# A change to a kernel

A Trainium2 kernel in raw Bass. Each change is traced through the code before it is run; then its result is given, and at the end why.

## The inputs

From the reference program:

~~~python
kernel_name = 'mk_vit_tower_d1_tok_img256_r4_f80869'
~~~

The reference program's inputs, by name, type and shape:

~~~text
x: float32 [16, 1, 224, 224]
L0_tok_W: float32 [64, 64]
L0_tok_b: float32 [64]
L0_attn_W_ih: float32 [64, 64]
L0_attn_W_hh: float32 [64, 64]
L0_attn_b_ih: float32 [64]
L0_attn_b_hh: float32 [64]
L0_ffn_gate_w: float32 [64, 16]
L0_ffn_gate_b: float32 [16]
L0_ffn_w1: float32 [16, 64, 128]
L0_ffn_b1: float32 [16, 128]
L0_ffn_w2: float32 [16, 128, 64]
L0_ffn_b2: float32 [16, 64]
L0_ffn_gamma: float32 [64]
L0_ffn_beta: float32 [64]
~~~

## The kernel

This version passes the check below. Parts that the changes do not touch are left out, as marked.

~~~python
import concourse.bass as bass
from concourse import mybir
from contextlib import ExitStack
def vit_tower_kernel(nc, x_in, tok, cell_w, cell_b, gate_w, gate_b,
                     w1, b1, w2, b2, gamma, beta, out):
    f32 = mybir.dt.float32
    f32r = mybir.dt.float32r
    i32 = mybir.dt.int32
    ALU = mybir.AluOpType
    ACT = mybir.ActivationFunctionType
    X = mybir.AxisListType.X
    D = cell_w.shape[2]
    STEPS = out.shape[0]
    P = out.shape[1]
    TILES = out.shape[2]
    TOK = P * TILES
    HALF = TOK // 2
    E = w1.shape[1]
    Q = E // 2
    F = w1.shape[2]
    K_IN = tok.shape[1] - 1
    PAIRS = (TILES + 1) // 2
    EVEN = 2 * PAIRS
    FIRST = P * PAIRS
    REST = TOK - FIRST
    W = D + 1 + E
    EPS = 1e-5
    FAR = -1.0e30
    RING = 4
    LANES = 3
    PARTS = 4
    assert 2 * D == 128 and K_IN == D and PAIRS * W <= 512 and F == 128 and FIRST <= 512 and HALF <= 512 and EVEN * D <= 512
    assert Q % RING == 0 and (STEPS - 4) % 2 == 0
    gates_dram = nc.dram_tensor("gates_dram", (STEPS, E, EVEN * P), f32)
    h2_dram = nc.dram_tensor("h2_dram", (STEPS, P, TILES, W), f32)
    ctx = ExitStack()
    with ctx:
        def sb(name, shape, dt=f32):
            return ctx.enter_context(nc.sbuf_tensor(name, shape, dt))
        def ps(name, banks):
            return ctx.enter_context(nc.psum_tensor(name, [128, 512 * banks], f32))
        def sem(name):
            return ctx.enter_context(nc.semaphore(name))
        tokt = sb("tokt", [D, K_IN + 1])
        tokw = sb("tokw", [2 * D, W])
        tokb = sb("tokb", [P, W])
        cell = sb("cell", [2 * D, 2, D])
        rbias = sb("rbias", [2 * D, 2])
        rb = sb("rb", [2 * D, 1])
        w1f = sb("w1f", [2 * D, E, F])
# ... lines 51 to 83 left out
        gt = sb("gt", [2 * E, FIRST])
# ... lines 85 to 92 left out
        pZ = [ps(f"pZ{i}", 2) for i in range(2)]
        pO = ps("pO", 2)
        pA = ps("pA", 1)
        pB = ps("pB", 1)
        class Chain:
            def __init__(self, name, stages):
                self.sem, self.stages = sem(name), stages.split()
            def wait(self, eng, step, stage):
                eng.wait_ge(self.sem, step * len(self.stages) + self.stages.index(stage) + 1)
        EMBED = Chain("embed_stage", "square var rstd")
        TURN = Chain("turn_stage", "norm turned xn1t_odd xn1t")
        STATE = Chain("state_stage", "pre hid_odd hid hid_turned h2_even h2")
        MIX = Chain("mix_stage", "square var rstd x2 hi lo turned_a turned_b xt_a xt_b")
        GATE = Chain("gate_stage", "scaled biased max1 hit1 ranked1 first1 best1 without "
                                   "max2 hit2 ranked2 first2 best2 diff exp den p1 p2 g1 g2 gates turned gt")
        CLOSE = Chain("close_stage", "turned center_a center square var rstd norm gamma out")
        LAST = Chain("last_close_stage", "turned center square var rstd norm out_a out_b")
        def at(t, steady, first=None):
            return first if first is not None and known(t, 1) else steady
        embed_loaded = sem("embed_weights_loaded")
        cell_loaded = sem("cell_weights_loaded")
        gate_loaded = sem("w1_and_gate_weights_loaded")
        experts_loaded = sem("expert_weights_loaded")
        xload = [sem(f"x_loaded_{i}") for i in range(2)]
        consts = sem("constants_set")
        rb_set = sem("rb_set")
# ... lines 119 to 125 left out
        h1_kept = sem("h1_kept")
        h2_stored = sem("h2_stored")
        h2_loaded = sem("h2_loaded")
        h2b_set = sem("h2b_set")
        gamma_applied = sem("last_gamma_applied")
        gt_stored = sem("gates_stored")
        spread_in = [sem(f"spread_loaded_{i}") for i in range(PARTS)]
        w2_summed = sem("w2_summed")
        w2_centred = sem("w2_centred")
        b2_turned = sem("b2_centred_by_pe")
        b2_centred = sem("b2_centred")
        z_ready = sem("z_ready")
        h_ready = sem("h_ready")
# ... lines 139 to 141 left out
        stored = sem("out_stored")
        def halves(tensor):
            return tensor[:, :].rearrange("p (b c) -> p b c", b=2)[:, :, 0:HALF]
        def tiles_of(bank):
            return bank[0:P, 0:TILES * D].rearrange("p (i d) -> p i d", d=D)
        def wide_tiles(bank, n, base=0):
            return bank[0:P, base:base + n * W].rearrange("p (i w) -> p i w", w=W)
        some_tiles = (slice(0, TILES, 2), slice(1, TILES, 2))
        wide = (wide_tiles(pA, PAIRS), wide_tiles(pB, TILES - PAIRS))
        wide_z = (wide_tiles(pZ[0], PAIRS), wide_tiles(pZ[0], TILES - PAIRS, 512))
        w1_parts = (slice(0, Q), slice(Q, E))
        def embedded_in(s):
            return wide_z if s in (1, 2) else wide
        def xn1_turned_in(s):
            return pZ[1] if s == 1 else pA
        def over_d(ap):
            return ap.unsqueeze(2).to_broadcast([P, TILES, D])
        def over_e(ap):
            return ap.unsqueeze(2).to_broadcast([P, TILES, E])
        def over_tiles(ap, n):
            return ap.unsqueeze(1).to_broadcast([P, TILES, n])
        def known(value, bound):
            return isinstance(value, int) and value < bound
        def run(eng, body):
            body(0, 0, experts=True, gate=True, mix=True, embed=True)
            for t in range(1, STEPS - 3, 2):
                body(t, 1, experts=True, gate=True, mix=True, embed=True, close=True)
                body(t + 1, 0, experts=True, gate=True, mix=True, embed=True, close=True)
            body(STEPS - 3, 1, experts=True, gate=True, mix=True, close=True)
            body(STEPS - 2, 0, experts=True, gate=True, close=True)
            body(STEPS - 1, 1, experts=True, close=True)
        LAST_PARTS = (slice(0, PAIRS), slice(PAIRS, TILES))
# ... lines 174 to 180 left out
        CELL_LOADED = 16 * len(cell_loads)
        GATE_LOADED = 16 * len(gate_loads)
        EXPERTS_LOADED = 16 * len(expert_loads)
# ... lines 184 to 186 left out
        FOLD_SET, EPS_SET, STATE_SET = 4, 6, 8
        RANK_SET, IDENT_SET = len(fills) + 3, len(fills) + 4
        @block.sync
        def _(sp):
            def load_x(s):
                if not known(s, 2):
                    sp.wait_ge(h1_made, s - 2 + 1)
                for k, (first, n) in enumerate(((0, FIRST), (FIRST, REST))):
                    sp.dma_start(xcur[s % 2][k * D:(k + 1) * D, 0:n],
                                 x_in[:, bass.ds(s * TOK + first, n)]).then_inc(xload[s % 2], 16)
            def keep_h2(s):
                STATE.wait(sp, s, "h2")
                sp.dma_start(h2_dram[bass.ds(s, 1), :, :, :].rearrange("s p i d -> (s p) i d"),
                             h2[:, :, :]).then_inc(h2_stored, 16)
            def fetch_h2(s):
                sp.wait_ge(h2_stored, 16 * s + 16)
                sp.dma_start(h2c[:, :, :], h2_dram[bass.ds(s, 1), :, :, :].rearrange("s p i d -> (s p) i d"))\
                    .then_inc(h2_loaded, 16)
            def spread_gates(s, par):
                GATE.wait(sp, s, "gt")
                rows = gates_dram[bass.ds(s, 1), :, :].rearrange("s e (i c) -> (s e) i c", i=PAIRS)
                for k in range(2):
                    n = TILES // 2 + 1 - k
                    sp.dma_start(rows[:, 0:n, k * P:(k + 1) * P],
                                 gt[k * E:(k + 1) * E, 0:n * P].rearrange("e (i p) -> e i p", p=P))\
                        .then_inc(gt_stored, 16)
                sp.wait_ge(gt_stored, 32 * s + 32)
                if not known(s, 2):
                    sp.wait_ge(p_ready, (s - 1) * 2 * Q)
                for part in range(PARTS):
                    for k in range(2):
                        q0, n = part * (Q // PARTS), Q // PARTS
                        src = gates_dram[bass.ds(s, 1), :, 0:TOK].rearrange("s (q k) n -> k s q n", k=2)[k]
                        sp.dma_start(spread[par][k * D:(k + 1) * D, q0:q0 + n, :],
                                     src[:, q0:q0 + n, :].to_broadcast([D, n, TOK])).then_inc(spread_in[part], 16)
            def store(s):
                CLOSE.wait(sp, s, "out")
                sp.dma_start(out[bass.ds(s, 1), :, :, :].rearrange("s p i d -> (s p) i d"), yo[:, :, :])\
                    .then_inc(stored, 16)
            def body(t, par, experts=False, gate=False, mix=False, embed=False, close=False):
                if embed and known(t + 4, STEPS):
                    load_x(t + 4)
# ... lines 229 to 240 left out
            for dst, src in embed_loads:
                sp.dma_start(dst, src).then_inc(embed_loaded, 16)
            for dst, src in cell_loads:
                sp.dma_start(dst, src).then_inc(cell_loaded, 16)
            load_x(1)
            for dst, src in gate_loads:
                sp.dma_start(dst, src).then_inc(gate_loaded, 16)
            load_x(2)
            load_x(3)
            for dst, src in expert_loads:
                sp.dma_start(dst, src).then_inc(experts_loaded, 16)
            keep_h2(0)
            spread_gates(0, 0)
# ... lines 254 to 280 left out
            def rstd(chain, s, lane):
                chain.wait(pool, s, "var")
                if chain is EMBED and not known(s, 1):
                    TURN.wait(pool, s - 1, "norm")
                nc.gpsimd.tensor_tensor(inv_std[:, lane, :], var[:, lane, :], nhalf[:, :], ALU.pow)\
                    .then_inc(chain.sem, 1)
            def bias_h1(s, par):
                pool.wait_ge(h1_kept, 2 * s + 2)
                nc.gpsimd.tensor_tensor(h1[par][:, :, :], h1[par][:, :, :], over_tiles(tokb[:, :], W), ALU.add)\
                    .then_inc(h1_biased, 1)
            def add_beta(s):
                pool.wait_ge(experts_loaded, EXPERTS_LOADED)
                pool.wait_ge(h2_loaded, 16 * s + 16)
                nc.gpsimd.tensor_tensor(h2b[:, :, :], h2c[:, :, 0:D], over_tiles(bet[:, :], D), ALU.add)\
                    .then_inc(h2b_set, 1)
                pool.wait_ge(h2b_set, 2 * s + 1)
                nc.gpsimd.tensor_tensor(h2b[:, :, :], h2b[:, :, :], h2c[:, :, D:D + 1].to_broadcast([P, TILES, D]),
                                        ALU.add).then_inc(h2b_set, 1)
            def close_out(s):
                CLOSE.wait(pool, s, "norm")
                nc.gpsimd.tensor_tensor(yn[:, :, :], yn[:, :, :], over_tiles(gam[:, :], D), ALU.mult)\
                    .then_inc(CLOSE.sem, 1)
                CLOSE.wait(pool, s, "gamma")
                pool.wait_ge(h2b_set, 2 * s + 2)
                pool.wait_ge(stored, 16 * s + 16)
                nc.gpsimd.tensor_tensor(yo[:, :, :], yn[:, :, :], h2b[:, :, :], ALU.add).then_inc(CLOSE.sem, 1)
# ... lines 307 to 327 left out
        def _(act):
            def keep_h1(s, par):
                act.wait_ge(h1_made, s + 1)
                if not known(s, 2):
                    STATE.wait(act, s - 2, "h2")
                for some, fresh in zip(some_tiles, wide):
                    nc.scalar.activation(h1[par][:, some, :], fresh, ACT.Copy).then_inc(h1_kept, 1)
            def keep_xt(s, par):
                MIX.wait(act, s, "turned_b")
                if not known(s, 2):
                    act.wait_ge(summed, (s - 2) * Q + 1)
                nc.scalar.activation(xt[par][:, 0:FIRST], pA[:, 0:FIRST], ACT.Copy).then_inc(MIX.sem, 1)
                nc.scalar.activation(xt[par][:, FIRST:TOK], pB[:, 0:REST], ACT.Copy).then_inc(MIX.sem, 1)
            def square(chain, s, stage, lane, centred):
                chain.wait(act, s, stage)
                nc.scalar.activation(sq[:, lane, :, 0:D], centred, ACT.Square, scale=D ** -0.5).then_inc(chain.sem, 1)
            def square_h1(s, par):
                if known(s, 3):
                    act.wait_ge(h1_kept, 2 * s + 2)
                else:
                    act.wait_ge(h1_biased, s - 2)
                if not known(s, 1):
                    EMBED.wait(act, s - 1, "rstd")
                nc.scalar.activation(sq[:, 0, :, 0:D], h1[par][:, :, 0:D], ACT.Square, scale=D ** -0.5)\
                    .then_inc(EMBED.sem, 1)
            def close_norm(s):
                CLOSE.wait(act, s, "rstd")
                for i in range(TILES):
                    last = nc.scalar.activation(yn[:, i, :], cen[:, i, :], ACT.Copy, scale=inv_std[:, 2, i:i + 1])
                last.then_inc(CLOSE.sem, 1)
            def keep_xn1t(s):
                turned = xn1_turned_in(s)
                TURN.wait(act, s, "turned")
                if not known(s, 1):
                    STATE.wait(act, s - 1, "pre")
                if known(s, 1):
                    act.wait_ge(consts, STATE_SET)
                nc.scalar.activation(state[D:2 * D, 1, 0:REST], turned[D:2 * D, 0:REST], ACT.Copy).then_inc(TURN.sem, 1)
                nc.scalar.activation(state[0:D, 0, :], turned[0:D, 0:FIRST], ACT.Copy).then_inc(TURN.sem, 1)
            def new_hidden(s):
                STATE.wait(act, s, "pre")
                nc.scalar.activation(state[0:D, 1, 0:REST], pA[0:D, 0:REST], ACT.Tanh, bias=rb[0:D, 0:1])\
                    .then_inc(STATE.sem, 1)
                nc.scalar.activation(state[D:2 * D, 0, :], pA[D:2 * D, 0:FIRST], ACT.Tanh, bias=rb[D:2 * D, 0:1])\
                    .then_inc(STATE.sem, 1)
            def high_part(s):
                MIX.wait(act, s, "x2")
                nc.scalar.activation(x2hl[:, :, 0, :], x2[:, :, :], ACT.Copy).then_inc(MIX.sem, 1)
            def exp_gap(s):
                GATE.wait(act, s, "diff")
                nc.scalar.activation(tv[:, 5, :], tv[:, 4, :], ACT.Exp).then_inc(GATE.sem, 1)
            def keep_gt(s):
                GATE.wait(act, s, "turned")
                if not known(s, 1):
                    act.wait_ge(gt_stored, 32 * s)
                nc.scalar.activation(gt[:, :], pB[0:2 * E, 0:FIRST], ACT.Copy).then_inc(GATE.sem, 1)
            def square_h2(s):
                STATE.wait(act, s, "h2")
                nc.scalar.activation(sq[:, 1, :, 0:D], h2[:, :, 0:D], ACT.Square, scale=D ** -0.5).then_inc(MIX.sem, 1)
            def w1_high_part(k):
                act.wait_ge(gate_loaded, GATE_LOADED)
                some = w1_parts[k]
                nc.scalar.activation(w1hi[:, some, :], w1f[:, some, :], ACT.Copy).then_inc(w1_high, 1)
            def relu(t, u):
                n = t * E + u
                act.wait_ge(z_ready, n + 1)
                if known(n, 1):
                    act.wait_ge(experts_loaded, EXPERTS_LOADED)
                if not known(n, RING):
                    act.wait_ge(y_ready, t * E + 2 * (u // 2) - RING + 2)
                nc.scalar.activation(hexp[u % RING][:, :].rearrange("p (b c) -> p b c", b=2),
                                     halves(pZ[u % 2]), ACT.Relu, bias=b1c[:, u:u + 1]).then_inc(h_ready, 1)
            def body(t, par, experts=False, gate=False, mix=False, embed=False, close=False):
                for u in range(E):
                    if experts and not (known(t, 1) and u < 2):
                        relu(t, u)
                    if gate and u == at(t, 1, first=5):
                        keep_xt(t + 1, 1 - par)
                    if embed and u == at(t, 9, first=11):
                        keep_h1(t + 3, 1 - par)
                    if mix and u == 3:
                        keep_xn1t(t + 2)
                    if mix and u == at(t, 5, first=7):
                        new_hidden(t + 2)
                    if gate and u == at(t, 6, first=8):
                        exp_gap(t + 1)
                    if gate and u == at(t, 11, first=13):
                        keep_gt(t + 1)
                    if mix and u == at(t, 9, first=11):
                        square_h2(t + 2)
                    if close and u == 13:
                        square(CLOSE, t - 1, "center", 2, cen[:, :, :])
                    if embed and u == 13:
                        square_h1(t + 3, 1 - par)
                    if known(t, 1) and u == 2:
                        high_part(t + 1)
                    if mix and u == 15:
                        high_part(t + 2)
                    if close and u == 15:
                        close_norm(t - 1)
            act.wait_ge(weights_made, 1)
            nc.scalar.activation(fold[:, D + 1:W], pA[:, 0:E], ACT.Copy).then_inc(weights_made, 1)
            act.wait_ge(weights_made, 3)
            nc.scalar.activation(tokw[:, :], pB[:, 0:W], ACT.Copy).then_inc(weights_made, 1)
            square_h1(0, 0)
            square_h1(1, 1)
            w1_high_part(0)
            keep_xn1t(0)
            w1_high_part(1)
            act.wait_ge(rb_set, 1)
            new_hidden(0)
            keep_xn1t(1)
            square_h2(0)
            new_hidden(1)
            high_part(0)
            act.wait_ge(b2_turned, 1)
            nc.scalar.activation(b2c[:, :], pO[:, 0:Q], ACT.Copy).then_inc(b2_centred, 1)
            square_h1(2, 0)
            keep_xt(0, 0)
            exp_gap(0)
            keep_gt(0)
            relu(0, 0)
            relu(0, 1)
            square_h2(1)
            run(act, body)
            CLOSE.wait(act, STEPS - 2, "norm")
            LAST.wait(act, 0, "turned")
            nc.scalar.activation(cen[:, :, :], tiles_of(pA), ACT.Copy).then_inc(LAST.sem, 1)
            square(LAST, 0, "center", 2, cen[:, :, :])
        @block.vector
        def _(dve):
            def norm_var(chain, s, lane):
                chain.wait(dve, s, "square")
                nc.vector.tensor_reduce(var[:, lane, :], sq[:, lane, :, :], X, ALU.add).then_inc(chain.sem, 1)
            def norm_scale(chain, s, lane, dst, centred):
                chain.wait(dve, s, "rstd")
                nc.vector.tensor_tensor(dst, centred, over_d(inv_std[:, lane, :]), ALU.mult)\
                    .then_inc(chain.sem, 1)
            def scale_h1(s, par):
                EMBED.wait(dve, s, "rstd")
                if not known(s, 1):
                    TURN.wait(dve, s - 1, "xn1t")
                nc.vector.tensor_tensor(xn1[:, :, :], h1[par][:, :, 0:D], over_d(inv_std[:, 0, :]), ALU.mult)\
                    .then_inc(TURN.sem, 1)
            def keep_h1(s, par):
                dve.wait_ge(h1_made, s + 1)
                if not known(s, 2):
                    STATE.wait(dve, s - 2, "h2")
                for some, n, fresh in zip(some_tiles, (PAIRS, TILES - PAIRS), embedded_in(s)):
                    nc.vector.tensor_tensor(h1[par][:, some, :], fresh, tokb[:, :].unsqueeze(1).to_broadcast([P, n, W]),
                                            ALU.add).then_inc(h1_kept, 1)
            def add_state(s, par):
                STATE.wait(dve, s, "hid_turned")
                if not known(s, 1):
                    dve.wait_ge(h2_stored, 16 * s)
                for some, fresh in zip(some_tiles, wide):
                    nc.vector.tensor_tensor(h2[:, some, :], fresh, h1[par][:, some, :], ALU.add).then_inc(STATE.sem, 1)
            def close_center(s):
                CLOSE.wait(dve, s, "turned")
                for bank, some, n in ((pA, slice(0, PAIRS), PAIRS), (pB, slice(PAIRS, TILES), TILES - PAIRS)):
                    nc.vector.tensor_reduce(cen[:, some, :], bank[0:P, 0:n * 2 * D].rearrange("p (i k d) -> p i d k", k=2, d=D),
                                            X, ALU.add).then_inc(CLOSE.sem, 1)
            def low_part(s):
                MIX.wait(dve, s, "hi")
                nc.vector.tensor_tensor(x2hl[:, :, 1, :], x2[:, :, :], x2hl[:, :, 0, :].bitcast(f32),
                                        ALU.subtract).then_inc(MIX.sem, 1)
            def w1_low_part(k):
                dve.wait_ge(w1_high, k + 1)
                some = w1_parts[k]
                nc.vector.tensor_tensor(w1lo[:, some, :], w1f[:, some, :], w1hi[:, some, :].bitcast(f32), ALU.subtract)\
                    .then_inc(w1_low, 1)
            def bias_logits(s):
                MIX.wait(dve, s, "rstd")
                nc.vector.tensor_tensor(lg[:, :, :], h2[:, :, D + 1:W], over_e(inv_std[:, 1, :]), ALU.mult)\
                    .then_inc(GATE.sem, 1)
                GATE.wait(dve, s, "scaled")
                nc.vector.tensor_tensor(lg[:, :, :], lg[:, :, :], over_tiles(gbias[:, :], E), ALU.add)\
                    .then_inc(GATE.sem, 1)
            def find(s, k):
# ... lines 507 to 515 left out
                nc.vector.tensor_reduce(mark, hit[:, :, :], X, ALU.max).then_inc(GATE.sem, 1)
                GATE.wait(dve, s, f"first{k + 1}")
                nc.vector.tensor_tensor(one[:, :, :], hit[:, :, :], over_e(mark), ALU.is_equal).then_inc(GATE.sem, 1)
            def find_first(s):
                find(s, 0)
                GATE.wait(dve, s, "best1")
                nc.vector.scalar_tensor_tensor(out=lg[:, :, :], in0=best[0][:, :, :], scalar=FAR, in1=lg[:, :, :],
                                               op0=ALU.mult, op1=ALU.add).then_inc(GATE.sem, 1)
            def find_second(s):
                find(s, 1)
                nc.vector.tensor_tensor(tv[:, 4, :], tv[:, 1, :], tv[:, 0, :], ALU.subtract).then_inc(GATE.sem, 1)
            def gate_weights(s):
                GATE.wait(dve, s, "exp")
                nc.vector.tensor_scalar(tv[:, 6, :], tv[:, 5, :], 1.0, None, ALU.add).then_inc(GATE.sem, 1)
                GATE.wait(dve, s, "den")
                nc.vector.reciprocal(tv[:, 7, :], tv[:, 6, :]).then_inc(GATE.sem, 1)
                GATE.wait(dve, s, "p1")
                nc.vector.tensor_tensor(tv[:, 8, :], tv[:, 5, :], tv[:, 7, :], ALU.mult).then_inc(GATE.sem, 1)
                GATE.wait(dve, s, "p2")
                nc.vector.tensor_tensor(best[0][:, :, :], best[0][:, :, :], over_e(tv[:, 7, :]), ALU.mult)\
                    .then_inc(GATE.sem, 1)
                nc.vector.tensor_tensor(best[1][:, :, :], best[1][:, :, :], over_e(tv[:, 8, :]), ALU.mult)\
                    .then_inc(GATE.sem, 1)
                GATE.wait(dve, s, "g2")
                nc.vector.tensor_tensor(gates[:, 0:TILES, :], best[0][:, :, :], best[1][:, :, :], ALU.add)\
                    .then_inc(GATE.sem, 1)
            def product(step, q, par):
                n = step * Q + q
                if known(n, 1):
                    dve.wait_ge(b2_centred, 1)
                if q % (Q // PARTS) == 0:
                    dve.wait_ge(spread_in[q // (Q // PARTS)], (step + 1) * 2 * 16)
                if not known(n, RING):
                    dve.wait_ge(summed, n - RING + 1)
                for b in range(2):
                    dve.wait_ge(y_ready, 2 * n + b + 1)
                    nc.vector.scalar_tensor_tensor(
                        out=prod[q % RING][:, b * HALF:(b + 1) * HALF], in0=halves(pO)[:, b, :],
                        scalar=b2c[:, q:q + 1], in1=spread[par][:, q, b * HALF:(b + 1) * HALF],
                        op0=ALU.add, op1=ALU.mult).then_inc(p_ready, 1)
            def add(step, q, par):
                n = step * Q + q
                dve.wait_ge(p_ready, 2 * n + 2)
                if q == 0:
                    MIX.wait(dve, step, "xt_b")
                    sofar = xt[par][:, :].bitcast(f32)
                else:
                    dve.wait_ge(summed, n)
                    sofar = acc[par][:, :]
                nc.vector.tensor_tensor(acc[par][:, :], sofar, prod[q % RING][:, :], ALU.add).then_inc(summed, 1)
            def body(t, par, experts=False, gate=False, mix=False, embed=False, close=False):
                g, s, a, c = t + 1, t + 2, t + 3, t - 1
                for u in range(E):
# ... lines 569 to 576 left out
                        if u > 3:
                            add(t, u // 2 - 2, par)
                        elif not known(t, 1):
                            add(t - 1, Q - 2 + u // 2, 1 - par)
                    if mix and u == 0 and not known(t, 1):
                        scale_h1(s, par)
                    if known(t, 1) and u == 2:
                        norm_scale(MIX, g, 1, x2[:, :, :], h2[:, :, 0:D])
                    if known(t, 1) and u == 3:
                        low_part(g)
                    if gate and u == at(t, 1, first=4):
                        bias_logits(g)
                        find_first(g)
                    if mix and u == at(t, 7, first=9):
                        add_state(s, par)
# ... lines 592 to 599 left out
                    if embed and u == 14:
                        norm_var(EMBED, a, 0)
                    if mix and u == 13:
                        norm_scale(MIX, s, 1, x2[:, :, :], h2[:, :, 0:D])
                    if mix and u == 15:
                        low_part(s)
            dve.wait_ge(weights_made, 3)
            nc.vector.tensor_copy(tokb[:, :], pA[0:P, 0:W]).then_inc(tokb_made, 1)
            dve.wait_ge(tokb_made, 1)
            keep_h1(0, 0)
            dve.wait_ge(consts, EPS_SET)
            norm_var(EMBED, 0, 0)
            keep_h1(1, 1)
            dve.wait_ge(cell_loaded, CELL_LOADED)
            nc.vector.tensor_tensor(rb[:, :], rbias[:, 0:1], rbias[:, 1:2], ALU.add).then_inc(rb_set, 1)
            dve.wait_ge(gate_loaded, GATE_LOADED)
            dve.wait_ge(consts, RANK_SET)
            nc.vector.tensor_copy(rank[:, :], rank_i[:, :]).then_inc(rank_set, 1)
            scale_h1(0, 0)
            norm_var(EMBED, 1, 0)
            scale_h1(1, 1)
            w1_low_part(0)
            w1_low_part(1)
            dve.wait_ge(experts_loaded, EXPERTS_LOADED)
            nc.vector.tensor_reduce(w2sum[:, :], w2s[:, :, :], X, ALU.add).then_inc(w2_summed, 1)
            add_state(0, 0)
            norm_var(MIX, 0, 1)
            norm_scale(MIX, 0, 1, x2[:, :, :], h2[:, :, 0:D])
            dve.wait_ge(rank_set, 1)
            bias_logits(0)
            find_first(0)
            low_part(0)
            keep_h1(2, 0)
            find_second(0)
            norm_var(EMBED, 2, 0)
            gate_weights(0)
            dve.wait_ge(w2_summed, 1)
            nc.vector.scalar_tensor_tensor(out=w2s[:, :, :], in0=w2sum[:, :].unsqueeze(2).to_broadcast([F, E, D]),
                                           scalar=-1.0 / D, in1=w2s[:, :, :], op0=ALU.mult, op1=ALU.add)\
                .then_inc(w2_centred, 1)
            add_state(1, 1)
            norm_var(MIX, 1, 1)
# ... lines 642 to 657 left out
            dve.wait_ge(h2b_set, 2 * last + 2)
            dve.wait_ge(stored, 16 * STEPS)
            for some in LAST_PARTS:
                nc.vector.tensor_tensor(yo[:, some, :], yn[:, some, :], h2b[:, some, :], ALU.add).then_inc(LAST.sem, 1)
        @block.tensor
        def _(pe):
            pe.wait_ge(embed_loaded, 16 * len(embed_loads))
            pe.wait_ge(consts, FOLD_SET)
            for k in range(2):
                last = nc.tensor.matmul(pA[k * D:(k + 1) * D, 0:E], fold[0:D, 0:D], gw[:, :], start=True, stop=True)
            last.then_inc(weights_made, 1)
            pe.wait_ge(weights_made, 2)
            nc.tensor.matmul(pA[0:P, 0:W], tokt[:, K_IN:K_IN + 1].to_broadcast([D, P]), fold[0:D, :],
# ... lines 671 to 674 left out
            last.then_inc(weights_made, 1)
            pe.wait_ge(weights_made, 4)
            pe.wait_ge(tokb_made, 1)
            def embed_in(s):
                pe.wait_ge(xload[s % 2], 32 * (s // 2) + 32)
                if known(s, 3) and not known(s, 2):
                    pe.wait_ge(h1_kept, 2 * (s - 1) + 2)
                if not known(s, 3):
                    STATE.wait(pe, s - 1, "h2")
                for i in range(TILES):
                    rows = slice((i % 2) * D, (i % 2 + 1) * D)
                    last = nc.tensor.matmul(embedded_in(s)[i % 2][:, i // 2, :],
                                            xcur[s % 2][rows, (i // 2) * P:(i // 2 + 1) * P], tokw[rows, :],
                                            start=True, stop=True)
                last.then_inc(h1_made, 1)
            def embed_turn(s):
                TURN.wait(pe, s, "norm")
                if known(s, 3) and not known(s, 2):
                    STATE.wait(pe, s - 1, "h2")
                if not known(s, 3):
                    MIX.wait(pe, s - 1, "xt_b")
                for i in range(PAIRS):
                    n = min(2, TILES - 2 * i)
                    last = nc.tensor.transpose(xn1_turned_in(s)[0:n * D, i * P:(i + 1) * P],
                                               xn1[:, 2 * i:2 * i + n, :].rearrange("p a d -> p (a d)"),
                                               ident[0:P, 0:P])
                last.then_inc(TURN.sem, 1)
            def recur(s):
                TURN.wait(pe, s, "xn1t")
                if known(s, 2) and not known(s, 1):
                    STATE.wait(pe, s - 1, "h2")
                elif known(s, 3) and not known(s, 2):
                    MIX.wait(pe, s - 1, "xt_b")
                nc.tensor.matmul(pA[D:2 * D, 0:FIRST], cell[:, 0, :], state[:, 0, :], start=True, stop=True)
                nc.tensor.matmul(pA[0:D, 0:REST], cell[:, 1, :], state[:, 1, 0:REST], start=True, stop=True)\
                    .then_inc(STATE.sem, 1)
            def hidden_turn(s):
                STATE.wait(pe, s, "hid")
                if known(s, 2) and not known(s, 1):
                    GATE.wait(pe, s - 1, "gt")
                elif not known(s, 1):
                    MIX.wait(pe, s - 1, "xt_b")
                for i in range(TILES):
                    rows = slice(D, 2 * D) if i % 2 == 0 else slice(0, D)
                    last = nc.tensor.matmul(wide[i % 2][:, i // 2, :],
                                            state[rows, i % 2, (i // 2) * P:(i // 2 + 1) * P], fold[rows, :],
                                            start=True, stop=True)
                last.then_inc(STATE.sem, 1)
            def x2_turn(s):
                MIX.wait(pe, s, "lo")
                if not known(s, 1):
                    GATE.wait(pe, s - 1, "gt")
                if known(s, 2):
                    STATE.wait(pe, 1, "hid")
                    TURN.wait(pe, s + 1, "xn1t")
                if not known(s, 3):
                    CLOSE.wait(pe, s - 3, "center")
                for bank, first, end in ((pA, 0, PAIRS), (pB, PAIRS, TILES)):
                    for i in range(first, end):
                        last = nc.tensor.transpose(bank[:, (i - first) * P:(i - first + 1) * P],
                                                   x2hl[:, i, :, :].bitcast(f32).rearrange("p a d -> p (a d)"),
                                                   ident[0:P, 0:P])
                    last.then_inc(MIX.sem, 1)
            def gates_turn(s, embed):
                GATE.wait(pe, s, "gates")
                if embed and not known(s, 1):
                    pe.wait_ge(h1_kept, 2 * (s + 2) + 2)
                elif known(s, 1):
                    MIX.wait(pe, s, "xt_b")
                for i in range(PAIRS):
                    last = nc.tensor.transpose(pB[0:2 * E, i * P:(i + 1) * P],
                                               gates[:, 2 * i:2 * i + 2, :].rearrange("p a e -> p (a e)"),
                                               ident[0:P, 0:P])
                last.then_inc(GATE.sem, 1)
            def first_layer(t, e, par):
                n = t * E + e
                if e == 0:
                    MIX.wait(pe, t, "xt_b")
                if known(n, 1):
                    pe.wait_ge(w1_low, 2)
                    pe.wait_ge(h1_kept, 2 * 2 + 2)
                if known(n, 2) and not known(n, 1):
                    TURN.wait(pe, 1, "xn1t")
                if not known(n, 2):
                    pe.wait_ge(h_ready, n - 1)
                for b in range(2):
                    for k, w in enumerate((w1hi, w1lo)):
                        last = nc.tensor.matmul(halves(pZ[e % 2])[:, b, :], w[:, e, :],
                                                xt[par][:, b * HALF:(b + 1) * HALF], start=(k == 0), stop=(k == 1))
                last.then_inc(z_ready, 1)
            def second_layer(t, q):
                n = t * Q + q
                pe.wait_ge(h_ready, 2 * n + 2)
                if known(n, 1):
                    pe.wait_ge(w2_centred, 1)
                    pe.wait_ge(b2_centred, 1)
                for b in range(2):
                    if not known(n, 1):
                        pe.wait_ge(p_ready, 2 * n - 1 + b)
                    for k in range(2):
                        e = 2 * q + k
                        last = nc.tensor.matmul(halves(pO)[k * D:(k + 1) * D, b, :], w2s[:, e, :],
                                                hexp[e % RING][:, b * HALF:(b + 1) * HALF], start=True, stop=True)
                    last.then_inc(y_ready, 1)
            def sum_turn(s, par, gate=False, mix=False):
                pe.wait_ge(summed, s * Q + Q)
                if gate:
                    GATE.wait(pe, s + 2, "gt")
                if mix:
                    STATE.wait(pe, s + 3, "h2")
                if not known(s, 1):
                    CLOSE.wait(pe, s - 1, "out")
# ... lines 787 to 791 left out
            def last_sum_turn(s, par):
                n = s * Q + Q - 1
                pe.wait_ge(summed, n)
                CLOSE.wait(pe, s - 1, "center")
                for i in range(TILES):
                    nc.tensor.matmul(tiles_of(pA)[:, i, :], acc[par][:, i * P:(i + 1) * P], fold[:, 0:D],
                                     start=(i == 0), stop=False)
                pe.wait_ge(p_ready, 2 * n + 2)
                for i in range(TILES):
                    last = nc.tensor.matmul(tiles_of(pA)[:, i, :], prod[(Q - 1) % RING][:, i * P:(i + 1) * P],
                                            fold[:, 0:D], start=False, stop=(i == TILES - 1))
                last.then_inc(LAST.sem, 1)
            def body(t, par, experts=False, gate=False, mix=False, embed=False, close=False):
                for u in range(E):
                    if experts and not (known(t, 1) and u < 2):
                        first_layer(t, u, par)
                    if mix and u == 3:
                        embed_turn(t + 2)
                    if gate and known(t, 1) and u == 5:
                        x2_turn(t + 1)
                    if mix and u == at(t, 5, first=7):
                        recur(t + 2)
                    if gate and u == at(t, 11, first=13):
                        gates_turn(t + 1, embed)
                    if experts and u % 2 == 1:
                        if u > 1:
                            second_layer(t, u // 2 - 1)
                        elif not known(t, 1):
# ... lines 820 to 823 left out
                        embed_in(t + 3)
                    if close and u == 11:
                        sum_turn(t - 1, 1 - par, gate, mix)
                    if gate and not known(t, 1) and u == 1:
                        x2_turn(t + 1)
            embed_in(0)
            embed_in(1)
            pe.wait_ge(consts, IDENT_SET)
            embed_turn(0)
            pe.wait_ge(cell_loaded, CELL_LOADED)
            recur(0)
            embed_turn(1)
            hidden_turn(0)
            recur(1)
            embed_in(2)
            pe.wait_ge(experts_loaded, EXPERTS_LOADED)
            for k in range(2):
                rows = slice(k * D, (k + 1) * D)
                last = nc.tensor.matmul(pO[rows, 0:Q], fold[rows, 0:D], b2f[rows, :], start=True, stop=True)
            last.then_inc(b2_turned, 1)
            x2_turn(0)
            first_layer(0, 0, 0)
            gates_turn(0, True)
            first_layer(0, 1, 0)
            hidden_turn(1)
            run(pe, body)
            second_layer(STEPS - 1, Q - 1)
            last_sum_turn(STEPS - 1, (STEPS - 1) % 2)
def kernel(**inputs):
# ... lines 853 to 856 left out
    steps, _, height, width = inputs["x"].shape
# ... lines 858 to 862 left out
    def a(name):
        return np.asarray(inputs["L0_" + name])
# ... lines 865 to 868 left out
    arrays = {
        "x_in": x, "tok": np.concatenate([a("tok_W"), a("tok_b")[:, None]], 1),
        "cell_w": np.stack([np.concatenate([w_ih, w_hh]), np.concatenate([w_hh, w_ih])], 1),
        "cell_b": np.tile(np.stack([a("attn_b_ih"), a("attn_b_hh")], 1), (2, 1)),
# ... lines 873 to 878 left out
    args = [nc.dram_tensor(k, v.shape, mb.dt.from_np(v.dtype), kind="ExternalInput").ap() for k, v in arrays.items()]
    out = nc.dram_tensor("out", (steps, p, tiles, d), mb.dt.float32, kind="ExternalOutput").ap()
# ... lines 881 to 884 left out
~~~

## The check

Each version is built for the chip and then run in the instruction-level simulator with its race detector on. The run must end, and the outputs must be finite and agree with the reference within bounds. A version can fail by a data race, a semaphore race, a deadlock, NaN or inf, wrong values, a read of memory that it has not written, or a refusal by the build. The simulator fills memory that was never written with NaN and refuses most reads of bytes that still belong to an earlier tile. The race detector takes semaphore waits and drains, with what follows from them, as order. Queue order serves between TensorE's matmuls and transposes, except in the row-tile case below; on another engine it does not order a compute instruction's write after an earlier compute instruction's read, whatever the distance. It also counts as data races, when nothing orders them, two engines on one PSUM bank and 32-partition quadrant, reads included; two matmuls from different row tiles of one tiling mode into one bank and quadrant; and two Pool instructions in which different Q7 cores both read or both write the same 16 partitions, the cores being counted from each operand's start partition. A wait on an engine's compute instruction covers its earlier compute instructions. Most reads of SBUF or PSUM bytes last written under another tensor's name are refused, padding included.

## Change 1, to the kernel above

~~~diff
--- before.py
+++ after.py
@@ -41,6 +41,7 @@
             return ctx.enter_context(nc.psum_tensor(name, [128, 512 * banks], f32))
         def sem(name):
             return ctx.enter_context(nc.semaphore(name))
+        busy = sb("busy", [128, 512], f32r)
         tokt = sb("tokt", [D, K_IN + 1])
         tokw = sb("tokw", [2 * D, W])
         tokb = sb("tokb", [P, W])
@@ -109,6 +110,7 @@
         LAST = Chain("last_close_stage", "turned center square var rstd norm out_a out_b")
         def at(t, steady, first=None):
             return first if first is not None and known(t, 1) else steady
+        busy_set = sem("busy_set")
         embed_loaded = sem("embed_weights_loaded")
         cell_loaded = sem("cell_weights_loaded")
         gate_loaded = sem("w1_and_gate_weights_loaded")
@@ -148,12 +150,14 @@
             return bank[0:P, base:base + n * W].rearrange("p (i w) -> p i w", w=W)
         some_tiles = (slice(0, TILES, 2), slice(1, TILES, 2))
         wide = (wide_tiles(pA, PAIRS), wide_tiles(pB, TILES - PAIRS))
-        wide_z = (wide_tiles(pZ[0], PAIRS), wide_tiles(pZ[0], TILES - PAIRS, 512))
+        wide_z = [(wide_tiles(z, PAIRS), wide_tiles(z, TILES - PAIRS, 512)) for z in pZ]
         w1_parts = (slice(0, Q), slice(Q, E))
         def embedded_in(s):
-            return wide_z if s in (1, 2) else wide
+            return wide_z[s - 1] if s in (1, 2) else wide
         def xn1_turned_in(s):
             return pZ[1] if s == 1 else pA
+        def gates_turned_in(s):
+            return pO if known(s, 1) else pB
         def over_d(ap):
             return ap.unsqueeze(2).to_broadcast([P, TILES, D])
         def over_e(ap):
@@ -213,9 +217,11 @@
                 sp.wait_ge(gt_stored, 32 * s + 32)
                 if not known(s, 2):
                     sp.wait_ge(p_ready, (s - 1) * 2 * Q)
-                for part in range(PARTS):
+                pieces = [(part, part * (Q // PARTS), Q // PARTS) for part in range(PARTS)]
+                if known(s, 1):
+                    pieces[0:1] = [(0, q, 1) for q in range(Q // PARTS)]
+                for part, q0, n in pieces:
                     for k in range(2):
-                        q0, n = part * (Q // PARTS), Q // PARTS
                         src = gates_dram[bass.ds(s, 1), :, 0:TOK].rearrange("s (q k) n -> k s q n", k=2)[k]
                         sp.dma_start(spread[par][k * D:(k + 1) * D, q0:q0 + n, :],
                                      src[:, q0:q0 + n, :].to_broadcast([D, n, TOK])).then_inc(spread_in[part], 16)
@@ -380,7 +386,7 @@
                 GATE.wait(act, s, "turned")
                 if not known(s, 1):
                     act.wait_ge(gt_stored, 32 * s)
-                nc.scalar.activation(gt[:, :], pB[0:2 * E, 0:FIRST], ACT.Copy).then_inc(GATE.sem, 1)
+                nc.scalar.activation(gt[:, :], gates_turned_in(s)[0:2 * E, 0:FIRST], ACT.Copy).then_inc(GATE.sem, 1)
             def square_h2(s):
                 STATE.wait(act, s, "h2")
                 nc.scalar.activation(sq[:, 1, :, 0:D], h2[:, :, 0:D], ACT.Square, scale=D ** -0.5).then_inc(MIX.sem, 1)
@@ -401,13 +407,13 @@
                 for u in range(E):
                     if experts and not (known(t, 1) and u < 2):
                         relu(t, u)
-                    if gate and u == at(t, 1, first=5):
+                    if gate and u == at(t, 1, first=7):
                         keep_xt(t + 1, 1 - par)
                     if embed and u == at(t, 9, first=11):
                         keep_h1(t + 3, 1 - par)
                     if mix and u == 3:
                         keep_xn1t(t + 2)
-                    if mix and u == at(t, 5, first=7):
+                    if mix and u == 5:
                         new_hidden(t + 2)
                     if gate and u == at(t, 6, first=8):
                         exp_gap(t + 1)
@@ -419,7 +425,7 @@
                         square(CLOSE, t - 1, "center", 2, cen[:, :, :])
                     if embed and u == 13:
                         square_h1(t + 3, 1 - par)
-                    if known(t, 1) and u == 2:
+                    if known(t, 1) and u == 4:
                         high_part(t + 1)
                     if mix and u == 15:
                         high_part(t + 2)
@@ -430,22 +436,22 @@
             act.wait_ge(weights_made, 3)
             nc.scalar.activation(tokw[:, :], pB[:, 0:W], ACT.Copy).then_inc(weights_made, 1)
             square_h1(0, 0)
-            square_h1(1, 1)
             w1_high_part(0)
             keep_xn1t(0)
             w1_high_part(1)
             act.wait_ge(rb_set, 1)
             new_hidden(0)
+            square_h1(1, 1)
+            square_h2(0)
             keep_xn1t(1)
-            square_h2(0)
             new_hidden(1)
             high_part(0)
             act.wait_ge(b2_turned, 1)
             nc.scalar.activation(b2c[:, :], pO[:, 0:Q], ACT.Copy).then_inc(b2_centred, 1)
+            exp_gap(0)
+            keep_xt(0, 0)
+            keep_gt(0)
             square_h1(2, 0)
-            keep_xt(0, 0)
-            exp_gap(0)
-            keep_gt(0)
             relu(0, 0)
             relu(0, 1)
             square_h2(1)
@@ -543,8 +549,12 @@
                 n = step * Q + q
                 if known(n, 1):
                     dve.wait_ge(b2_centred, 1)
-                if q % (Q // PARTS) == 0:
-                    dve.wait_ge(spread_in[q // (Q // PARTS)], (step + 1) * 2 * 16)
+                if known(step, 1) and q < Q // PARTS:
+                    dve.wait_ge(spread_in[0], (q + 1) * 2 * 16)
+                elif q % (Q // PARTS) == 0:
+                    part = q // (Q // PARTS)
+                    pieces = step + 1 if part else step + Q // PARTS
+                    dve.wait_ge(spread_in[part], pieces * 2 * 16)
                 if not known(n, RING):
                     dve.wait_ge(summed, n - RING + 1)
                 for b in range(2):
@@ -580,9 +590,9 @@
                             add(t - 1, Q - 2 + u // 2, 1 - par)
                     if mix and u == 0 and not known(t, 1):
                         scale_h1(s, par)
-                    if known(t, 1) and u == 2:
+                    if known(t, 1) and u == 3:
                         norm_scale(MIX, g, 1, x2[:, :, :], h2[:, :, 0:D])
-                    if known(t, 1) and u == 3:
+                    if known(t, 1) and u == 5:
                         low_part(g)
                     if gate and u == at(t, 1, first=4):
                         bias_logits(g)
@@ -603,36 +613,37 @@
                         norm_scale(MIX, s, 1, x2[:, :, :], h2[:, :, 0:D])
                     if mix and u == 15:
                         low_part(s)
+            nc.vector.memset(busy[:, :].bitcast(f32), 0.0).then_inc(busy_set, 1)
             dve.wait_ge(weights_made, 3)
             nc.vector.tensor_copy(tokb[:, :], pA[0:P, 0:W]).then_inc(tokb_made, 1)
             dve.wait_ge(tokb_made, 1)
             keep_h1(0, 0)
             dve.wait_ge(consts, EPS_SET)
             norm_var(EMBED, 0, 0)
-            keep_h1(1, 1)
             dve.wait_ge(cell_loaded, CELL_LOADED)
             nc.vector.tensor_tensor(rb[:, :], rbias[:, 0:1], rbias[:, 1:2], ALU.add).then_inc(rb_set, 1)
+            scale_h1(0, 0)
             dve.wait_ge(gate_loaded, GATE_LOADED)
             dve.wait_ge(consts, RANK_SET)
             nc.vector.tensor_copy(rank[:, :], rank_i[:, :]).then_inc(rank_set, 1)
-            scale_h1(0, 0)
+            w1_low_part(0)
+            keep_h1(1, 1)
+            w1_low_part(1)
             norm_var(EMBED, 1, 0)
-            scale_h1(1, 1)
-            w1_low_part(0)
-            w1_low_part(1)
             dve.wait_ge(experts_loaded, EXPERTS_LOADED)
             nc.vector.tensor_reduce(w2sum[:, :], w2s[:, :, :], X, ALU.add).then_inc(w2_summed, 1)
             add_state(0, 0)
+            scale_h1(1, 1)
             norm_var(MIX, 0, 1)
             norm_scale(MIX, 0, 1, x2[:, :, :], h2[:, :, 0:D])
             dve.wait_ge(rank_set, 1)
             bias_logits(0)
             find_first(0)
+            find_second(0)
             low_part(0)
+            gate_weights(0)
             keep_h1(2, 0)
-            find_second(0)
             norm_var(EMBED, 2, 0)
-            gate_weights(0)
             dve.wait_ge(w2_summed, 1)
             nc.vector.scalar_tensor_tensor(out=w2s[:, :, :], in0=w2sum[:, :].unsqueeze(2).to_broadcast([F, E, D]),
                                            scalar=-1.0 / D, in1=w2s[:, :, :], op0=ALU.mult, op1=ALU.add)\
@@ -661,6 +672,11 @@
                 nc.vector.tensor_tensor(yo[:, some, :], yn[:, some, :], h2b[:, some, :], ALU.add).then_inc(LAST.sem, 1)
         @block.tensor
         def _(pe):
+            def keep_busy(n):
+                for _ in range(n):
+                    nc.tensor.matmul(pO[:, 512:1024], busy[:, 0:128], busy[:, :], start=True, stop=True)
+            pe.wait_ge(busy_set, 1)
+            keep_busy(6)
             pe.wait_ge(embed_loaded, 16 * len(embed_loads))
             pe.wait_ge(consts, FOLD_SET)
             for k in range(2):
@@ -678,7 +694,7 @@
             def embed_in(s):
                 pe.wait_ge(xload[s % 2], 32 * (s // 2) + 32)
                 if known(s, 3) and not known(s, 2):
-                    pe.wait_ge(h1_kept, 2 * (s - 1) + 2)
+                    TURN.wait(pe, s - 1, "xn1t")
                 if not known(s, 3):
                     STATE.wait(pe, s - 1, "h2")
                 for i in range(TILES):
@@ -703,16 +719,12 @@
                 TURN.wait(pe, s, "xn1t")
                 if known(s, 2) and not known(s, 1):
                     STATE.wait(pe, s - 1, "h2")
-                elif known(s, 3) and not known(s, 2):
-                    MIX.wait(pe, s - 1, "xt_b")
                 nc.tensor.matmul(pA[D:2 * D, 0:FIRST], cell[:, 0, :], state[:, 0, :], start=True, stop=True)
                 nc.tensor.matmul(pA[0:D, 0:REST], cell[:, 1, :], state[:, 1, 0:REST], start=True, stop=True)\
                     .then_inc(STATE.sem, 1)
             def hidden_turn(s):
                 STATE.wait(pe, s, "hid")
-                if known(s, 2) and not known(s, 1):
-                    GATE.wait(pe, s - 1, "gt")
-                elif not known(s, 1):
+                if not known(s, 1):
                     MIX.wait(pe, s - 1, "xt_b")
                 for i in range(TILES):
                     rows = slice(D, 2 * D) if i % 2 == 0 else slice(0, D)
@@ -725,8 +737,7 @@
                 if not known(s, 1):
                     GATE.wait(pe, s - 1, "gt")
                 if known(s, 2):
-                    STATE.wait(pe, 1, "hid")
-                    TURN.wait(pe, s + 1, "xn1t")
+                    STATE.wait(pe, s + 1, "hid")
                 if not known(s, 3):
                     CLOSE.wait(pe, s - 3, "center")
                 for bank, first, end in ((pA, 0, PAIRS), (pB, PAIRS, TILES)):
@@ -740,9 +751,9 @@
                 if embed and not known(s, 1):
                     pe.wait_ge(h1_kept, 2 * (s + 2) + 2)
                 elif known(s, 1):
-                    MIX.wait(pe, s, "xt_b")
+                    pe.wait_ge(b2_centred, 1)
                 for i in range(PAIRS):
-                    last = nc.tensor.transpose(pB[0:2 * E, i * P:(i + 1) * P],
+                    last = nc.tensor.transpose(gates_turned_in(s)[0:2 * E, i * P:(i + 1) * P],
                                                gates[:, 2 * i:2 * i + 2, :].rearrange("p a e -> p (a e)"),
                                                ident[0:P, 0:P])
                 last.then_inc(GATE.sem, 1)
@@ -752,9 +763,9 @@
                     MIX.wait(pe, t, "xt_b")
                 if known(n, 1):
                     pe.wait_ge(w1_low, 2)
+                    pe.wait_ge(h1_kept, 2 * 1 + 2)
+                if known(n, 2) and not known(n, 1):
                     pe.wait_ge(h1_kept, 2 * 2 + 2)
-                if known(n, 2) and not known(n, 1):
-                    TURN.wait(pe, 1, "xn1t")
                 if not known(n, 2):
                     pe.wait_ge(h_ready, n - 1)
                 for b in range(2):
@@ -768,6 +779,7 @@
                 if known(n, 1):
                     pe.wait_ge(w2_centred, 1)
                     pe.wait_ge(b2_centred, 1)
+                    GATE.wait(pe, 0, "gt")
                 for b in range(2):
                     if not known(n, 1):
                         pe.wait_ge(p_ready, 2 * n - 1 + b)
@@ -807,10 +819,10 @@
                         first_layer(t, u, par)
                     if mix and u == 3:
                         embed_turn(t + 2)
-                    if gate and known(t, 1) and u == 5:
+                    if mix and u == 5:
+                        recur(t + 2)
+                    if gate and known(t, 1) and u == 7:
                         x2_turn(t + 1)
-                    if mix and u == at(t, 5, first=7):
-                        recur(t + 2)
                     if gate and u == at(t, 11, first=13):
                         gates_turn(t + 1, embed)
                     if experts and u % 2 == 1:
@@ -827,13 +839,15 @@
                     if gate and not known(t, 1) and u == 1:
                         x2_turn(t + 1)
             embed_in(0)
-            embed_in(1)
+            keep_busy(9)
             pe.wait_ge(consts, IDENT_SET)
             embed_turn(0)
+            embed_in(1)
             pe.wait_ge(cell_loaded, CELL_LOADED)
             recur(0)
+            keep_busy(4)
+            hidden_turn(0)
             embed_turn(1)
-            hidden_turn(0)
             recur(1)
             embed_in(2)
             pe.wait_ge(experts_loaded, EXPERTS_LOADED)
@@ -841,9 +855,10 @@
                 rows = slice(k * D, (k + 1) * D)
                 last = nc.tensor.matmul(pO[rows, 0:Q], fold[rows, 0:D], b2f[rows, :], start=True, stop=True)
             last.then_inc(b2_turned, 1)
+            keep_busy(10)
             x2_turn(0)
+            gates_turn(0, True)
             first_layer(0, 0, 0)
-            gates_turn(0, True)
             first_layer(0, 1, 0)
             hidden_turn(1)
             run(pe, body)
~~~

### Trace

1. Hunks in order.
   - `busy` [128,512] f32r in SBUF, plus semaphore `busy_set`.
   - `wide_z` becomes a list: step 1 embeds into pZ[0], step 2 into pZ[1].
   - `gates_turned_in`: step 0 uses pO bank 0, later steps pB.
   - `spread_gates`: at s=0, part 0 is cut into Q//PARTS pieces on `spread_in[0]`.
   - `keep_gt` reads the new bank.
   - Scalar body: first-trip positions of `keep_xt`, `new_hidden`, `high_part`; prologue reordered.
   - `product`: new counts on `spread_in`.
   - Vector body: `norm_scale` and `low_part` at u=3 and 5; memset of `busy`; prologue reordered.
   - Tensor engine: `keep_busy` into pO[:,512:1024]; waits changed in `embed_in`, `recur`, `hidden_turn`, `x2_turn`, `gates_turn`, `first_layer`, `second_layer`; `recur` moved before `x2_turn` in trip 0; prologue reordered.
   Partly left out: body, find, kernel, sum_turn, and the Pool engine's issue order.

2. `busy`: does anything read it before it is written? `memset(busy[:, :].bitcast(f32), 0.0)` increments `busy_set`, and the tensor engine has `pe.wait_ge(busy_set, 1)` before `keep_busy(6)`. Shapes are 128 stationary columns, 512 moving and a 512-column fp32 output, exactly one bank. 2 KiB per partition is small growth.

3. pO bank 1 is also the b=1 half of `halves(pO)`. The first `second_layer` comes later on the tensor queue than `keep_busy(10)`, and the Trainium skill's PSUM page says matmuls complete in program order. Vector reads of that half need `y_ready`. The b2 result and Scalar's copy of it are columns 0:Q, bank 0. No meeting of engines in bank 1.

4. pO bank 0 for gates(0): b2 product, then Scalar's copy to `b2c`, then `gates_turn(0)` behind `pe.wait_ge(b2_centred, 1)`, then `keep_gt(0)`, then `second_layer(0,0)` behind `GATE.wait(pe, 0, "gt")`. Each hand-over has a wait.

5. pZ reuse. `embed_in(1)` writes pZ[0], and `keep_h1(1)` brings `h1_kept` to 4. `first_layer(0,0)` writes pZ[0] after `h1_kept` 2*1+2 = 4. `embed_turn(1)` writes pZ[1], drained by `keep_xn1t(1)`; `embed_in(2)` waits for TURN(1) "xn1t". `keep_h1(2)` brings `h1_kept` to 6, and `first_layer(0,1)` waits for 2*2+2 = 6 before writing pZ[1]. The removed TURN wait in `first_layer` is covered by the one now in `embed_in(2)`.

6. Prologue deadlock? Tensor: `embed_in(0)`, `embed_turn(0)`, `embed_in(1)`, `recur(0)`, `hidden_turn(0)`, `embed_turn(1)`. Vector's `scale_h1(1)`, needed by `embed_turn(1)`, now follows `add_state(0)`, which needs `hidden_turn(0)`; that now precedes `embed_turn(1)`. Scalar's `square_h1(1)` follows `new_hidden(0)` and needs h1_kept 4 from `embed_in(1)`, already issued. `square_h2(0)` needs `add_state(0)`, which does not need `keep_xn1t(1)`. The cycle does not form on the printed engines. Vector's variance order stays EMBED0, EMBED1, MIX0, EMBED2, MIX1, so Pool sees the same sequence of requests.

7. Gate prologue. `exp_gap(0)` needs `find_second(0)`, issued before `low_part(0)`. `low_part(0)` needs `high_part(0)`, which precedes `exp_gap(0)` on Scalar. `gate_weights(0)` then feeds `gates_turn(0)`. `keep_h1(2)` follows it and needs only h1_made 3; `square_h1(2)` follows `keep_gt(0)`. It progresses.

8. pA and pB hand-overs. `recur(1)` waits for STATE(0) "h2". `x2_turn(0)` waits for STATE(1) "hid", so pA is drained. `hidden_turn(1)` waits for MIX(0) "xt_b"; its lost "gt" wait guarded pB, which gates(0) no longer use. In trip 0, `embed_turn(2)` waits for STATE(1) "h2", `recur(2)` follows it and TURN(2) "xn1t", and `x2_turn(1)` at u=7 waits for STATE(2) "hid". The dropped "xt_b" wait in `recur(2)` is moot, since x2_turn(1) now comes after. Scalar's `new_hidden(2)` at u=5 needs relu up to 5, which needs y_ready 2 from `second_layer(0,0)` at u=3, earlier on the tensor queue. `high_part(1)` at u=4 follows norm_scale at u=3 and feeds `low_part(1)` at u=5.

9. `spread_in` totals. The printed body ends at u=15, so E=16, Q=8, Q//PARTS=2. At s=0, part 0 has pieces (0,0,1) and (0,1,1), each with k=0 and 1: four DMAs, 64 on `spread_in[0]`. Other parts give 32. For step 1, part 0, `pieces = step + Q // PARTS` = 3, a wait of 96, and 64+32 = 96. For a last step S it is 32*(S+2), also the total. Parts 1 to 3 wait for 32*(step+1). These totals are right, and `p_ready` holds later spreads back.

10. The partial wait: `dve.wait_ge(spread_in[0], (q + 1) * 2 * 16)`. At q=0 this is 32 of a final 64. Can only the two q=0 DMAs supply those 32? The loop `for part, q0, n in pieces: for k in range(2): sp.dma_start(...).then_inc(spread_in[part], 16)` issues all four with no wait between. The destination has D=64 partitions, so each copy uses 16 SDMA engines, each posting its own +1.

11. The Trainium skill's DMA page says such engines finish independently, that completion is not FIFO per issuing queue, and that a count shared by two DMAs in flight can be filled by the later one's early completions. For example, 30 increments from q=0 plus 2 from q=1 reach 32 while two engines' share of `spread[0][:, 0, :]` has not landed. Queue order on sync does not rescue it. Does another wait in `product(0,0)` cover it? `b2_centred` and `y_ready` do not involve these DMAs; `gt_stored` precedes them. Nothing closes it.

12. Do other shared DMA semaphores hide the same pattern? `xload` waits for 32 with the next load behind `h1_made`; `gt_stored` waits for both stores; the loads wait for full sums. Only the new q=0 wait is for a part of what is in flight. At q=1 the wait is 64, the total.

13. Weighing: the bank moves, reorderings and removed waits each have a closing line. The one open place is the wait for 32 on `spread_in[0]`, which increments of the q=1 pieces can meet. It follows from the code on every schedule as an ambiguity of the semaphore; the stale read of `spread` is its consequence. The forecast is a semaphore race reported at that wait, with a data race the next likeliest label.

Verdict before the run: it fails with a semaphore race (chance of passing: 10 in 100).

### Result

The version failed with a semaphore race.

~~~text
SemaphoreRace: DVE (I-2200) waits for semaphore $129 spread_loaded_0 >= 32, which can be met by SP (I-80) (incremented it to 16), SP (I-81) (incremented it to 32) and also by SP (I-82) (incremented it to 48), SP (I-83) (incremented it to 64): on hardware the wait may pass after either.
~~~

## Trying a fix

Steps 10 and 11 found this fault. DVE I-2200 is the `product(0,0)` wait for `spread_loaded_0 >= 32`; SP I-80 and I-81 are the q=0 copies it needs, and I-82 and I-83 the q=1 copies that can also meet it. The q=0 copies need their own semaphore.

~~~diff
--- before.py
+++ after.py
@@ -132,5 +132,5 @@
         gamma_applied = sem("last_gamma_applied")
         gt_stored = sem("gates_stored")
-        spread_in = [sem(f"spread_loaded_{i}") for i in range(PARTS)]
+        spread_in = [sem(f"spread_loaded_{i}") for i in range(PARTS + 1)]
         w2_summed = sem("w2_summed")
         w2_centred = sem("w2_centred")
@@ -220,5 +220,5 @@
                 pieces = [(part, part * (Q // PARTS), Q // PARTS) for part in range(PARTS)]
                 if known(s, 1):
-                    pieces[0:1] = [(0, q, 1) for q in range(Q // PARTS)]
+                    pieces[0:1] = [(PARTS, 0, 1), (0, 1, Q // PARTS - 1)]
                 for part, q0, n in pieces:
                     for k in range(2):
@@ -550,10 +550,10 @@
                 if known(n, 1):
                     dve.wait_ge(b2_centred, 1)
-                if known(step, 1) and q < Q // PARTS:
-                    dve.wait_ge(spread_in[0], (q + 1) * 2 * 16)
+                if known(n, 1):
+                    dve.wait_ge(spread_in[PARTS], 2 * 16)
+                elif known(n, 2):
+                    dve.wait_ge(spread_in[0], 2 * 16)
                 elif q % (Q // PARTS) == 0:
-                    part = q // (Q // PARTS)
-                    pieces = step + 1 if part else step + Q // PARTS
-                    dve.wait_ge(spread_in[part], pieces * 2 * 16)
+                    dve.wait_ge(spread_in[q // (Q // PARTS)], (step + 1) * 2 * 16)
                 if not known(n, RING):
                     dve.wait_ge(summed, n - RING + 1)
~~~

Each wait at step 0 now asks for the whole sum issued so far on its semaphore: 32 on `spread_in[PARTS]` for q=0 and 32 on `spread_in[0]` for q=1. Every step then adds 32 to `spread_in[0]`, so the steady waits return to the passing kernel's counts. One more semaphore is used. The main risk is another fault in the reordered prologue that this message hid; the trace and the printed waits show none. Chance of passing: 88 in 100.

The patched version passed the check.

The run confirms that the race on the wait for 32 is gone and that no other fault shows in the check; the patched version was not run on a chip. The patch cures the fault: `product(0, 0)` still starts on the q=0 pair alone, so that overlap is kept, and the price is one more semaphore. The bank moves, reorderings and removed waits passed only together, and none is proven alone.

## Why change 1 failed

The deciding rule stands in the Trainium skill's DMA page: each copy's 16 increments come from engines that finish independently, so two DMAs in flight that share a semaphore can satisfy a wait early. Before the change, the wait for part 0 at step 0 asked for both copies that step 0 put on its semaphore. A chip could be harmed too: that page records stale partitions from this pattern on trn2. This kernel's failure on a chip was not run.

The trace in hindsight. The forecast of the trace was right, and steps 10 and 11 decided it.

Step 6 is false in "needs h1_kept 4 from `embed_in(1)`": `embed_in` increments `h1_made`; `keep_h1(1)` on the Vector engine brings `h1_kept` to 4. Step 7 is false in "needs only h1_made 3": with s=2, `keep_h1` also has `STATE.wait(dve, s - 2, "h2")`, met by the earlier `add_state(0, 0)`. Step 9 is too broad in "`p_ready` holds later spreads back": under `if not known(s, 2)`, `spread_gates(1)` has no such wait, and a later one waits only for the products up to two steps before. None of these changes the finding.

The patched version keeps the bank moves, reorderings and removed waits, so those doubts close for this check. The comparison in step 12 rests partly on left-out sync lines.

To carry over. When a DMA is split so that a consumer can start on the first piece, check that no increment which a wait does not count can stand in for one that it does. An uncounted increment is safe if it is ordered after the wait, or after the increments that the wait counts. A piece awaited alone while a later one that is not so ordered is in flight therefore needs its own semaphore; issuing the later piece only behind a wait for the first would also be in order.
